# A change to a kernel

A Trainium2 kernel in raw Bass. Each change is traced through the code before it is run; then its result is given, and at the end why.

## The inputs

From the reference program:

~~~python
kernel_name = 'mk_early_fusion_d1_tok_img768_r4_1eea0d'
~~~

The reference program's inputs, by name, type and shape:

~~~text
x: float32 [16, 3, 128, 128]
txt: float32 [16, 32, 192]
L0_tok_patch_w: float32 [192, 3, 16, 16]
L0_tok_patch_b: float32 [192]
L0_tok_ln_g: float32 [192]
L0_tok_ln_b: float32 [192]
L0_tok_qkv_w: float32 [192, 576]
L0_tok_qkv_b: float32 [576]
L0_tok_proj_w: float32 [192, 192]
L0_tok_proj_b: float32 [192]
L0_tok_ff1_w: float32 [192, 768]
L0_tok_ff1_b: float32 [768]
L0_tok_ff2_w: float32 [768, 192]
L0_tok_ff2_b: float32 [192]
L0_attn_ln1_g: float32 [192]
L0_attn_ln1_b: float32 [192]
L0_attn_in_proj_w: float32 [192, 768]
L0_attn_conv_w: float32 [384, 4]
L0_attn_conv_b: float32 [384]
L0_attn_out_proj_w: float32 [384, 192]
L0_attn_ln2_g: float32 [192]
L0_attn_ln2_b: float32 [192]
L0_attn_qkv_w: float32 [192, 576]
L0_attn_qkv_b: float32 [576]
L0_attn_attn_proj_w: float32 [192, 192]
L0_attn_attn_proj_b: float32 [192]
L0_attn_ln3_g: float32 [192]
L0_attn_ln3_b: float32 [192]
L0_attn_ffn1_w: float32 [192, 768]
L0_attn_ffn1_b: float32 [768]
L0_attn_ffn2_w: float32 [768, 192]
L0_attn_ffn2_b: float32 [192]
L0_ffn_qkv_w: float32 [192, 2304]
L0_ffn_qkv_b: float32 [2304]
L0_ffn_q_norm_w: float32 [64]
L0_ffn_q_norm_b: float32 [64]
L0_ffn_k_norm_w: float32 [64]
L0_ffn_k_norm_b: float32 [64]
L0_ffn_wg_w: float32 [192, 10]
L0_ffn_wg0_w: float32 [192, 2]
L0_ffn_wg1_w: float32 [192, 2]
L0_ffn_proj_w: float32 [768, 192]
L0_ffn_proj_b: float32 [192]
~~~

## The kernel

This version passes the check below. Parts that the changes do not touch are left out, as marked.

~~~python
from contextlib import ExitStack
import numpy as np
import concourse.bass as bass
from concourse import mybir
F32 = mybir.dt.float32
ACT = mybir.ActivationFunctionType
ALU = mybir.AluOpType
AX = mybir.AxisListType
I32 = mybir.dt.int32
B, CH, IMG, P = 16, 3, 128, 16
D, F, NH = 192, 768, 12
NI, NT = (IMG // P) ** 2, 32
N = NI + NT
GS = 4
NG = B // GS
HC = 96
TA, TB = GS * NI, GS * N
HD, HD2 = D // NH, 64
DI, KC = 2 * D, 4
TILES_A, TILES_B = TA // 128, TB // 128
KP = CH * P * P // 128
EXPERTS = NH - 2
# ... lines 23 to 27 left out
V128 = {"conv_w": 0, "conv_b": 12, "q_w": 15, "q_b": 16, "k_w": 17, "k_b": 18, "n": 19}
STEPS_TEXT = {
# ... lines 30 to 38 left out
    c_v.0 c_qt.0=T0 c_v.1 c_s.0=T0 c_e.0 c_n.0 c_qk.2=T1 c_qt.1 a_f2.1 c_pt.0 a_h2.1 c_s.1=T0 c_o.0 c_e.1 c_qt.2=T1
    c_n.1 c_v.2 c_s.2=T0 c_e.2 warm.2 c_n.2 c_pt.1=T1 c_s.3 c_o.1 c_n.3 c_e.3 c_pt.2 c_v.3 c_pr.0 c_o.2 c_pt.3
# ... lines 41 to 47 left out
    warm.24 warm.25 b_u.3 warm.26 c_g c_qk.0=T0 c_qk.1=T1 c_v.0 c_qt.0=T0 c_v.1 c_s.0=T0 c_n.0 c_e.0 c_qk.2=T1
    c_qt.1=T0 c_pt.0=T1 c_s.1=T0 warm.27 c_o.0 c_e.1 c_qt.2=T1 c_v.2 warm.28 c_n.1 c_s.2=T0 c_n.2 c_pt.1=T1 c_e.2
    warm.29 c_s.3 c_o.1 c_e.3 c_n.3 c_pt.2 c_v.3 c_pr.0 c_o.2 c_pt.3 c_pr.1 c_o.3 c_pr.2=T1
# ... lines 51 to 64 left out
SLOT_OF = {"a_em": "S", "a_x0": "S", "a_f1": "T", "a_g1": "S", "a_f2": "S", "a_h2": "S", "a_qk": "D", "a_v": "S",
# ... lines 66 to 68 left out
           "b_f2": "T", "c_g": "S", "c_qk": "T", "c_qt": "T", "c_v": "D", "c_s": "T", "c_pt": "T", "c_o": "D",
           "c_pr": "T", "warm": "S"}
READ_BY = {
# ... lines 72 to 78 left out
    "b_q": lambda k: [("b_qT", 1)], "b_k": lambda k: [("b_kT", 1)], "b_v": lambda k: [("b_vB", 1)],
# ... lines 80 to 82 left out
    "c_qt": lambda k: [("c_qkT", k + 1)], "c_v": lambda k: [("c_v", k + 1)], "c_s": lambda k: [("c_sub", k + 1)],
    "c_pt": lambda k: [("c_pT", k + 1)], "c_o": lambda k: [("c_oT", k + 1)],
    "c_pr": lambda k: [("out_tm", k + 1)], "warm": lambda k: [],
}
class PsumFills:
    def __init__(self):
        self.at, self.start, self.per, self.last = {}, {}, {}, {}
        total = dict.fromkeys(("T0", "T1", "S0", "S1"), 0)
        for section in ("first", "loop", "last"):
            self.start[section] = dict(total)
            count = dict.fromkeys(total, 0)
            turn = {"T": 0, "S": 0}
            holder = {}
            for unit in ORDER[section]:
                if unit[0] not in SLOT_OF:
                    continue
                kind = SLOT_OF[unit[0]]
                slot = "S0" if kind == "D" else FIXED_SLOT[section].get(unit, kind + str(turn[kind] % 2))
                if kind != "D":
                    turn[kind] = int(slot[1]) + 1
                taken = ("S0", "S1") if kind == "D" else (slot,)
                before = sorted({holder[bank] for bank in taken if bank in holder})
                for bank in taken:
                    holder[bank] = unit
                count[slot] += 1
                self.at[section, unit] = (slot, before, count[slot])
            self.per[section] = count
            self.last[section] = sorted(set(holder.values()))
            for s in total:
                total[s] += count[s] * (NG - 1 if section == "loop" else 1)
FILLS = PsumFills()
assert FILLS.at["loop", ("b_ht", 0)][0] != FILLS.at["loop", LAST_FILL][0] != FILLS.at["last", ("b_ht", 0)][0]
PER_GROUP = {
    "x_in": 16, "txt_in": 16, "a_emb": 1, "a_stats": 2, "a_mv": 2, "a_root": ROOT_STEPS, "a_xn": 2, "x0T": 2,
    "a_h": 6, "x1T": 2, "a_qT": 1, "a_kT": 1, "a_kB": 4, "a_vB": 1, "a_max": 2, "a_sub": 2, "a_exp": 2, "a_pT": 2,
    "a_rec": 2, "a_on": 2, "a_oT": 2, "x2T": 1, "hT": 2,
    "h_tm": 1, "ln_stats": 12, "ln_mv": 12, "ln_root": 4 * ROOT_STEPS + 1, "ln_u": 12, "y_tm": 3, "lnT": 8,
    "xpad": 1, "sz": 1, "conv": 12, "conv_act": 3, "gate": 3, "x1_tm": 3, "b_qT": 1, "b_kT": 1, "b_kB": 8,
    "b_vB": 1, "b_max": 4, "b_sub": 4, "b_exp": 4, "b_pT": 4, "b_sum": 4, "b_rec": 4, "b_w": 4, "b_oT": 4, "x2_tm": 3,
# ... lines 122 to 128 stand in the diff
            in_proj, out_proj, qkv, attn_proj, ffn1, ffn2, ffn2_b, cqkv, cproj, cproj_b, cgate, out):
    ctx = ExitStack()
    with ctx:
        def sb(name, shape):
            return ctx.enter_context(nc.sbuf_tensor(name, shape, F32))
        def sem(name):
            return ctx.enter_context(nc.semaphore(name))
        w_patch = sb("w_patch", [128, KP, D])
        w_ident = sb("w_ident", [128, 128])
        w_pe = sb("w_pe", [HC, 2, NI])
        w_mask = sb("w_mask", [HC, 6])
        w_prio = sb("w_prio", [N, EXPERTS])
        v96 = sb("v96", [HC, V96["n"]])
        v128 = sb("v128", [128, V128["n"]])
        w_patch_b = sb("w_patch_b", [128, D])
        w_tff1 = sb("w_tff1", [HC + 1, 2, F])
        w_tff2 = sb("w_tff2", [128, F // 128, D])
        w_tqkv = sb("w_tqkv", [HC + 1, 2, 3 * D])
        w_tproj = sb("w_tproj", [HC + 1, 2, D])
        w_in = sb("w_in", [HC, 2, 2 * DI])
        w_out = sb("w_out", [128, DI // 128, D])
        w_qkv = sb("w_qkv", [HC + 1, 2, 3 * D])
        w_proj = sb("w_proj", [HC + 1, 2, D])
        w_ff1 = sb("w_ff1", [HC + 1, 2, F])
        w_ff2 = sb("w_ff2", [128, F // 128, D])
        w_ff2_b = sb("w_ff2_b", [128, D])
        w_cqkv = sb("w_cqkv", [HC + 1, 2, 3 * NH * HD2])
        w_cproj = sb("w_cproj", [128, NH * HD2 // 128, D])
# ... lines 157 to 172 left out
        a_vB = sb("a_vB", [128, GS, NH // 2, 2 * (HD + 1)])
# ... lines 174 to 179 left out
        hT = sb("hT", [HC, 2, GS, N])
# ... lines 181 to 183 left out
        u = sb("u", [128, TILES_B, D])
        bn = sb("bn", [128, TILES_B, 6])
        mv = sb("mv", [128, TILES_B, 2])
        seen = sb("seen", [128, TILES_A + TILES_B])
        root = sb("root", [128, 3, 2 * TILES_B])
        bT = sb("bT", [HC + 1, 2, TB])
        scratch = sb("scratch", [128, DI // 128 * GS * (N + KC - 1) + 2 * DI // 128 * TB])
        n0, n1 = DI // 128 * GS * (N + KC - 1), DI // 128 * TB
        xpad = scratch[:, 0:n0].rearrange("p (c s t) -> p c s t", c=DI // 128, s=GS)
        cv = scratch[:, n0:n0 + n1].rearrange("p (c s t) -> p c s t", c=DI // 128, s=GS)
        sz = scratch[:, n0 + n1:n0 + 2 * n1].rearrange("p (c t) -> p c t", c=DI // 128)
        qkw = 2 * NH * HD2
        sq = scratch[:, 0:qkw]
        qkn = (scratch[:, qkw:2 * qkw], x_in[:, :, :].rearrange("p j t -> p (j t)"))
        heads = sb("heads", [128, 4 * TB + GS * NH * 2 * HD])
        b_qT = heads[0:HC, 0:2 * TB].rearrange("p (c t) -> p c t", c=2)
        b_kT = heads[0:HC, 2 * TB:4 * TB].rearrange("p (c t) -> p c t", c=2)
        b_vB = heads[0:N, 4 * TB:].rearrange("p (s h d) -> p s h d", s=GS, h=NH)
        c_v = heads[0:N, 0:2 * NH * HD2].rearrange("p (b h d) -> p b h d", b=2, h=NH)
        b_kB = sb("b_kB", [128, 2 * 2 * 6 * N])
        b_kBv = b_kB[0:HC, :].rearrange("p (b c h t) -> p b c h t", b=2, c=2, h=6)
        c_oT = b_kB[:, :].rearrange("p (c t) -> p c t", c=NH * HD2 // 128)
        pr = sb("pr", [N, 2, NH * N])
        pT = sb("pT", [N, NH, N])
        smax = sb("smax", [N, 2, NH])
        psum = sb("psum", [N, 2, NH])
        rec = sb("rec", [N, 2, NH])
        gr = sb("gr", [N, 2, NH])
# ... lines 212 to 220 stand in the diff
              "T1": ctx.enter_context(nc.psum_tensor("psT1", [128, 3, 512], F32))}
        psS = ctx.enter_context(nc.psum_tensor("psS", [128, 2, 512], F32))
        S = {name: sem(name) for name in PER_GROUP}
        filled = {s: sem("filled_" + s) for s in ("T0", "T1", "S0", "S1")}
        loads = {n: sem("load_" + n) for n in ("patch", "vec", "tff1", "tff2", "tqkv", "tproj", "in", "out", "qkv",
                                               "proj", "ff1", "ff2", "cqkv", "cproj", "ident")}
        n_loads = {"patch": 1, "vec": 8, "tff1": 1, "tff2": 1, "tqkv": 1, "tproj": 1, "in": 1, "out": 1, "qkv": 1,
                   "proj": 1, "ff1": 1, "ff2": 1, "cqkv": 1, "cproj": 2, "ident": 1}
        s_set = sem("constants_set")
        s_mean = sem("weight_mean")
        s_centred = sem("weight_centred")
        AHEAD = ("out_tm",)
        class Where:
            def __init__(self, section, step, group_a, group_b):
                self.section, self.step, self.a, self.b = section, step, group_a, group_b
        def upto(name, group, k=None):
            return (group + (name in AHEAD)) * PER_GROUP[name] + (PER_GROUP[name] if k is None else k)
        def slot(w, unit):
            s = FILLS.at[w.section, unit][0]
            if s[0] == "T":
                return ps[s]
            return psS[:, :, :] if SLOT_OF[unit[0]] == "D" else psS[:, int(s[1]), :]
        def reads(w, units):
            most = {}
            for unit in units:
                for name, k in READ_BY[unit[0]](unit[1]):
                    most[name] = (max(k, most[name][0]) if name in most else k, w.a if unit[0][0] == "a" else w.b)
            return [(S[name], upto(name, group, k)) for name, (k, group) in most.items()]
        def reads_before(w, unit):
            return reads(w, FILLS.at[w.section, unit][1])
        def fill_count(w, unit):
            s, _, n = FILLS.at[w.section, unit]
            return w.step * FILLS.per[w.section][s] + FILLS.start[w.section][s] + n
        def fill_sem(w, unit):
            return filled[FILLS.at[w.section, unit][0]]
# ... lines 256 to 271 left out
        def col128(name, c=0):
            return v128[:, V128[name] + c:V128[name] + c + 1]
# ... lines 274 to 300 left out
        def _(pe):
# ... lines 302 to 334 left out
            def a_f1(w, j):
# ... lines 336 to 338 left out
                if w.section == "first" and j == 0:
                    pe.wait_ge(loads["tff1"], 16 * n_loads["tff1"])
                    pe.wait_ge(s_set, 1)
# ... lines 342 to 386 left out
            def a_v(w, _):
# ... lines 388 to 390 left out
                wv = w_tqkv[:, :, 2 * D:3 * D].rearrange("p c (n two d) -> p c two n d", two=2, d=HD)
                for s in range(GS):
                    for odd in range(2):
                        chunks(t[64 * odd:64 * odd + NI, s * HC:(s + 1) * HC],
                               lambda kc, k: x1T[0:k, kc, s * NI:(s + 1) * NI], lambda kc, k: wv[0:k, kc, odd],
                               fill_sem(w, ("a_v", 0)) if s == GS - 1 and odd else None)
# ... lines 397 to 472 left out
            def b_in(w, j):
# ... lines 474 to 479 left out
                for c in range(3):
                    f0 = j * DI + c * 128
                    chunks(t[:, c, 0:TB], lambda kc, k: w_in[0:k, kc, f0:f0 + 128], lambda kc, k: bT[0:k, kc, :],
# ... lines 483 to 498 left out
            def b_qk(w, name, f0):
# ... lines 500 to 504 left out
                for c in range(2):
                    chunks(t[0:HC, c, 0:TB], lambda kc, k: w_qkv[0:k, kc, f0 + c * HC:f0 + (c + 1) * HC],
                           lambda kc, k: bT[0:k, kc, :], fill_sem(w, (name, 0)) if c else None)
            def b_v(w, _):
# ... lines 509 to 511 left out
                for s in range(GS):
                    chunks(t[0:N, s // 2, (s % 2) * D:(s % 2 + 1) * D], lambda kc, k: bT[0:k, kc, s * N:(s + 1) * N],
                           lambda kc, k: w_qkv[0:k, kc, 2 * D:3 * D], fill_sem(w, ("b_v", 0)) if s == GS - 1 else None)
# ... lines 515 to 535 left out
            def b_o(w, s):
# ... lines 537 to 540 left out
                pe.wait_ge(S["b_vB"], upto("b_vB", w.b))
                for h in range(NH):
                    c, row = h // 6, h % 6 // 2 * 2 * HD
                    m = pe.matmul(t[row:row + 2 * HD, c * N:(c + 1) * N], b_vB[:, s, h, :], pT[:, h, :],
# ... lines 545 to 556 left out
            def b_f1(w, j):
# ... lines 558 to 562 left out
                for c in range(3):
                    f0 = (3 * j + c) * 128
                    chunks(t[:, c, 0:TB], lambda kc, k: w_ff1[0:k, kc, f0:f0 + 128], lambda kc, k: bT[0:k, kc, :],
# ... lines 566 to 572 left out
            def c_g(w, _):
# ... lines 574 to 579 left out
                for s in range(GS):
                    chunks(t[0:N, s * k14:(s + 1) * k14], lambda kc, k: bT[0:k, kc, s * N:(s + 1) * N],
                           lambda kc, k: w_cgate[0:k, kc, :], fill_sem(w, ("c_g", 0)) if s == GS - 1 else None,
# ... lines 583 to 586 left out
                t = slot(w, ("c_qk", tile))
                pe.wait_ge(s_centred, 2)
                pe.wait_ge(S["lnT"], upto("lnT", w.b, 8))
                for n in range(3):
                    chunks(t[:, n, :], lambda kc, k: bT[0:k, kc, tile * 128:(tile + 1) * 128],
                           lambda kc, k: w_cqkv[0:k, kc, n * 512:(n + 1) * 512],
                           fill_sem(w, ("c_qk", tile)) if n == 2 else None)
            def c_qt(w, tile):
                for sem_read, value in reads_before(w, ("c_qt", tile)):
                    pe.wait_ge(sem_read, value)
                t = slot(w, ("c_qt", tile))
                pe.wait_ge(S["qkn"], upto("qkn", w.b, tile + 1))
                for n in range(NH):
                    m = pe.transpose(t[:, n // 4, (n % 4) * 128:(n % 4 + 1) * 128],
                                     qkn[tile % 2][:, n * 128:(n + 1) * 128], w_ident[:, :])
                m.then_inc(fill_sem(w, ("c_qt", tile)), 1)
            def c_v_(w, s):
                for sem_read, value in reads_before(w, ("c_v", s)):
                    pe.wait_ge(sem_read, value)
                t = slot(w, ("c_v", s))
                half = NH * HD2 // 2
                for n in range(2):
                    f0 = 2 * NH * HD2 + n * half
                    chunks(t[0:N, n, 0:half], lambda kc, k: bT[0:k, kc, s * N:(s + 1) * N],
                           lambda kc, k: w_cqkv[0:k, kc, f0:f0 + half], fill_sem(w, ("c_v", s)) if n else None)
            def c_s(w, s):
                for sem_read, value in reads_before(w, ("c_s", s)):
                    pe.wait_ge(sem_read, value)
# ... lines 615 to 622 stand in the diff
                    pe.wait_ge(sem_read, value)
                pe.wait_ge(S["c_w"], upto("c_w", w.b, s + 1))
                turn_p(w, ("c_pt", s), s)
            def c_o(w, s):
                for sem_read, value in reads_before(w, ("c_o", s)):
                    pe.wait_ge(sem_read, value)
                t = slot(w, ("c_o", s))
                pe.wait_ge(S["c_pT"], upto("c_pT", w.b, s + 1))
                pe.wait_ge(S["c_v"], upto("c_v", w.b, min(s + 2, GS)))
# ... lines 632 to 638 stand in the diff
                    pe.wait_ge(sem_read, value)
                pe.wait_ge(S["c_oT"], upto("c_oT", w.b, samples_of(tile)))
                tm_product(w, ("c_pr", tile), c_oT, w_cproj, NH * HD2 // 128)
            def warm(w, k):
                for sem_read, value in reads_before(w, ("warm", k)):
                    pe.wait_ge(sem_read, value)
                t = slot(w, ("warm", k))
                if w.section == "first":
                    pe.wait_ge(loads["ident"], 16 * n_loads["ident"])
                m = pe.matmul(t[:, 0:2 * D], w_ident[:, :], w_patch[:, 0:2, :], start=True, stop=True)
                m.then_inc(fill_sem(w, ("warm", k)), 1)
            sections(pe, {"warm": warm, "a_em": a_em, "a_x0": a_x0, "a_f1": a_f1, "a_g1": a_g1, "a_h2": a_h2,
                          "a_f2": a_f2, "a_qk": a_qk, "a_v": a_v, "a_s": a_s,
                          "a_pt": a_pt, "a_o": a_o, "a_ot": a_ot, "a_pr": a_pr, "b_ht": b_ht, "b_u": b_u,
                          "b_in": b_in, "b_out": b_out, "b_q": lambda w, n: b_qk(w, "b_q", 0),
                          "b_k": lambda w, n: b_qk(w, "b_k", D), "b_v": b_v, "b_s": b_s, "b_pt": b_pt, "b_o": b_o,
                          "b_pr": b_pr, "b_f1": b_f1, "b_f2": b_f2, "c_g": c_g, "c_qk": c_qk,
                          "c_qt": c_qt, "c_v": c_v_, "c_s": c_s, "c_pt": c_pt, "c_o": c_o,
                          "c_pr": c_pr}, at_end=all_read)
        @block.scalar
        def _(act):
            act.wait_ge(s_set, 1)
            act.wait_ge(loads["vec"], 16 * n_loads["vec"])
            def a_f1(w, j):
                act.wait_ge(fill_sem(w, ("a_f1", j)), fill_count(w, ("a_f1", j)))
                t = slot(w, ("a_f1", j))
                for n in range(2):
                    act.activation(a_h[:, 2 * n:2 * n + 2, :], t[:, n, :].rearrange("p (c t) -> p c t", c=2),
# ... lines 667 to 679 left out
            def a_v(w, _):
                act.wait_ge(fill_sem(w, ("a_v", 0)), fill_count(w, ("a_v", 0)))
                t = slot(w, ("a_v", 0))
                for odd in range(2):
                    r = slice(64 * odd, 64 * odd + 64)
                    src = t[r, 0:GS * HC].rearrange("p (s n d) -> p s n d", s=GS, d=HD)
                    m = act.activation(a_vB[r, :, :, odd * (HD + 1):odd * (HD + 1) + HD], src, ACT.Copy)
                m.then_inc(S["a_vB"], 1)
            def a_e(w, t2):
                act.wait_ge(S["a_sub"], upto("a_sub", w.a, t2 + 1))
                act.activation(a_p[:, t2, :], a_p[:, t2, :], ACT.Exp, scale=HD ** -0.5).then_inc(S["a_exp"], 1)
# ... lines 691 to 712 left out
            def b_u(w, n):
                act.wait_ge(fill_sem(w, ("b_u", n)), fill_count(w, ("b_u", n)))
                t = slot(w, ("b_u", n))
                if n < 3:
                    act.activation(bT[0:HC, 0, :], t[0:HC, 0, 0:TB], ACT.Identity, scale=col96(f"ln{n + 1}_g", 0),
                                   bias=col96(f"ln{n + 1}_b", 0))\
                       .then_inc(S["lnT"], 1)
                else:
                    act.activation(bT[0:HC, 0, :], t[0:HC, 0, 0:TB], ACT.Copy)\
                       .then_inc(S["lnT"], 1)
            def b_in(w, j):
                act.wait_ge(fill_sem(w, ("b_in", j)), fill_count(w, ("b_in", j)))
                t = slot(w, ("b_in", j))
                if j == 0:
                    for c in range(3):
                        m = act.activation(xpad[:, c, :, KC - 1:], t[:, c, 0:TB].rearrange("p (s t) -> p s t", s=GS),
# ... lines 729 to 731 left out
                act.activation(sz, t[:, :, 0:TB], ACT.Silu).then_inc(S["sz"], 1)
# ... lines 733 to 735 left out
            def b_q(w, _):
                act.wait_ge(fill_sem(w, ("b_q", 0)), fill_count(w, ("b_q", 0)))
                t = slot(w, ("b_q", 0))
                act.activation(b_qT, t[0:HC, 0:2, 0:TB], ACT.Copy)\
                   .then_inc(S["b_qT"], 1)
            def b_v(w, _):
                act.wait_ge(fill_sem(w, ("b_v", 0)), fill_count(w, ("b_v", 0)))
                t = slot(w, ("b_v", 0))
                for n in range(2):
                    pairs = b_vB[:, 2 * n:2 * n + 2].rearrange("p s (j two) (half d) -> p (s j) (two half) d",
                                                               two=2, half=2)
                    m = act.activation(pairs[:, :, 0:4:3, :],
                                       t[0:N, n, 0:2 * D].rearrange("p (n two d) -> p n two d", two=2, d=HD), ACT.Copy)
                m.then_inc(S["b_vB"], 1)
            def numerators(w, stage, s, head):
                act.wait_ge(S[stage + "_sub"], upto(stage + "_sub", w.b, s + 1))
                act.activation(pr[:, s % 2, :], pr[:, s % 2, :], ACT.Exp, scale=head ** -0.5)\
                   .then_inc(S[stage + "_exp"], 1)
            def turned(w, stage, s):
                act.wait_ge(fill_sem(w, (stage + "_pt", s)), fill_count(w, (stage + "_pt", s)))
                t = slot(w, (stage + "_pt", s))
                act.activation(pT[:, :, :].rearrange("p (b h) t -> p b (h t)", b=3), t[0:N, :, 0:4 * N], ACT.Copy)\
                   .then_inc(S[stage + "_pT"], 1)
            def b_o(w, s):
                act.wait_ge(fill_sem(w, ("b_o", s)), fill_count(w, ("b_o", s)))
                t = slot(w, ("b_o", s))
                act.activation(bT[0:HC, :, s * N:(s + 1) * N], t[0:HC, 0:2 * N].rearrange("p (c t) -> p c t", c=2),
                               ACT.Copy).then_inc(S["b_oT"], 1)
            def b_f1(w, j):
                act.wait_ge(fill_sem(w, ("b_f1", j)), fill_count(w, ("b_f1", j)))
                t = slot(w, ("b_f1", j))
                act.activation(b_h[:, 3 * j:3 * j + 3, :], t[:, :, 0:TB], ACT.Gelu)\
                   .then_inc(S["b_h"], 1)
            def c_g(w, _):
                act.wait_ge(S["g_step"], upto("g_step", w.b, 4))
                act.activation(gsm[:, 1], gsm[:, 1], ACT.Exp).then_inc(S["g_exp"], 1)
            def c_qk(w, tile):
                act.wait_ge(fill_sem(w, ("c_qk", tile)), fill_count(w, ("c_qk", tile)))
                t = slot(w, ("c_qk", tile))
                if tile > 0:
                    act.wait_ge(S["ss"], upto("ss", w.b, tile))
                act.activation(sq.rearrange("p (b n) -> p b n", b=3), t[:, :, :], ACT.Square).then_inc(S["sq"], 1)
                if tile == 2:
                    act.wait_ge(fill_sem(w, ("c_qt", 0)), fill_count(w, ("c_qt", 0)))
                act.activation(qkn[tile % 2].rearrange("p (b n) -> p b n", b=3), t[:, :, :], ACT.Copy)\
                   .then_inc(S["qk_raw"], 1)
            def c_qt(w, tile):
                act.wait_ge(fill_sem(w, ("c_qt", tile)), fill_count(w, ("c_qt", tile)))
                t = slot(w, ("c_qt", tile))
# ... lines 785 to 795 stand in the diff
                if s >= 2:
                    act.wait_ge(S["c_oT"], upto("c_oT", w.b, s - 1))
                half = NH * HD2 // 2
                act.activation(c_v[:, s % 2, :, :].rearrange("p (b h) d -> p b h d", b=2),
                               t[0:N, :, 0:half].rearrange("p b (h d) -> p b h d", d=HD2), ACT.Copy)\
                   .then_inc(S["c_v"], 1)
            def c_o(w, s):
                act.wait_ge(fill_sem(w, ("c_o", s)), fill_count(w, ("c_o", s)))
                t = slot(w, ("c_o", s))
                act.activation(c_oT[:, :, s * N:(s + 1) * N].rearrange("p (b n) t -> p b n t", b=2),
                               t[:, :, 0:3 * N].rearrange("p b (n t) -> p b n t", t=N), ACT.Copy)\
                   .then_inc(S["c_oT"], 1)
            sections(act, {"a_f1": a_f1, "a_g1": a_g1, "a_qk": a_qk, "a_v": a_v, "a_e": a_e, "a_pt": a_pt,
                           "a_ot": a_ot, "b_ht": b_ht, "b_u": b_u, "b_in": b_in, "b_q": b_q,
                           "b_v": b_v, "b_e": lambda w, s: numerators(w, "b", s, HD),
                           "b_pt": lambda w, s: turned(w, "b", s), "b_o": b_o, "b_f1": b_f1,
                           "c_qk": c_qk, "c_qt": c_qt, "c_v": c_v_, "c_g": c_g,
                           "c_e": lambda w, s: numerators(w, "c", s, HD2), "c_pt": lambda w, s: turned(w, "c", s),
                           "c_o": c_o})
        @block.vector
        def _(dve):
# ... lines 817 to 824 stand in the diff
                m = dve.memset(a_vB[64 * odd:64 * odd + 64, :, :, c:c + 1], 1.0)
            m.then_inc(s_set, 1)
            dve.wait_ge(loads["vec"], 16 * n_loads["vec"])
            for c in range(2):
                dve.tensor_scalar(w_pe[:, c, :], w_pe[:, c, :], col96("tok_b", c), None, ALU.add).then_inc(s_set, 1)
            dve.wait_ge(s_set, 4)
            def inverse_root(tile, n, name, group, done, starts):
                x, y, t = (tile[:, r, 0:n] for r in range(3))
                count = [done]
                def ordered(ins):
                    ins.then_inc(S[name], 1)
                    count[0] += 1
                    dve.wait_ge(S[name], upto(name, group, count[0]))
                for start in starts:
                    ordered(start())
                ordered(dve.tensor_scalar(y.bitcast(I32), x.bitcast(I32), 1, None, ALU.logical_shift_right))
                ordered(dve.tensor_scalar(y.bitcast(I32), y.bitcast(I32), -1.0, float(ROOT_SEED), ALU.mult, ALU.add))
                for _ in range(ROOT_ROUNDS):
                    ordered(dve.tensor_tensor(t, y, y, ALU.mult))
                    ordered(dve.scalar_tensor_tensor(out=t, in0=t, scalar=-0.5, in1=x, op0=ALU.mult, op1=ALU.mult))
                    ordered(dve.scalar_tensor_tensor(out=y, in0=t, scalar=1.5, in1=y, op0=ALU.add, op1=ALU.mult))
            def a_en(w, _):
                dve.wait_ge(fill_sem(w, ("a_em", 0)), fill_count(w, ("a_em", 0)))
                t = slot(w, ("a_em", 0))
                pb = w_patch_b[:, :].unsqueeze(1).to_broadcast([128, TILES_A, D])
                dve.tensor_tensor(a_emb[:, :, :], t[:, 0:TILES_A * D].rearrange("p (n d) -> p n d", n=TILES_A), pb,
                                  ALU.add)\
                   .then_inc(S["a_emb"], 1)
# ... lines 853 to 862 left out
                for n in range(TILES_A):
                    dve.tensor_scalar(a_emb[:, n, :], a_emb[:, n, :], a_mv[:, n, 0:1], a_root[:, 1, n:n + 1],
                                      ALU.subtract, ALU.mult).then_inc(S["a_xn"], 1)
            def a_x0(w, _):
                dve.wait_ge(fill_sem(w, ("a_x0", 0)), fill_count(w, ("a_x0", 0)))
                t = slot(w, ("a_x0", 0)).rearrange("p (c s t) -> p c s t", c=2, s=GS)
                for c in range(2):
                    pe_c = w_pe[:, c, :].unsqueeze(1).to_broadcast([HC, GS, NI])
                    m = dve.scalar_tensor_tensor(out=x0T[0:HC, c, :].rearrange("p (s t) -> p s t", s=GS),
                                                 in0=t[0:HC, c], scalar=col96("tok_g", c), in1=pe_c, op0=ALU.mult,
                                                 op1=ALU.add).then_inc(S["x0T"], 1)
            def a_f2_chunk(w, name, j, c):
# ... lines 875 to 878 left out
                else:
                    dve.scalar_tensor_tensor(
                        out=hT[:, c, :, 0:NI], in0=t.rearrange("p (s t) -> p s t", s=GS),
                        scalar=col96("tok_ff2_b", c), in1=x2T[0:HC, c, :].rearrange("p (s t) -> p s t", s=GS),
                        op0=ALU.add, op1=ALU.add).then_inc(S["hT"], 1)
            def a_s(w, t2):
# ... lines 885 to 889 left out
                mb = a_max[:, t2, :].rearrange("p (b h) -> p b h", b=2).unsqueeze(3).to_broadcast([128, 2, 6, NI])
                dve.tensor_tensor(a_p[:, t2, :].rearrange("p (b h k) -> p b h k", b=2, k=NI), t, mb, ALU.subtract)\
                   .then_inc(S["a_sub"], 1)
            def a_o(w, t2):
# ... lines 894 to 897 left out
                dve.tensor_tensor(a_on[:, :].rearrange("p (h d) -> p h d", h=NH), t[:, :, 0:HD],
                                  a_rec[:, t2, :].unsqueeze(2).to_broadcast([128, NH, HD]), ALU.mult)\
# ... lines 900 to 913 left out
            def deviations(w, n):
                one = lambda: dve.tensor_scalar(root[:, 0, 0:TILES_B], mv[:, :, 1], EPS, None, ALU.add)
                both = lambda: dve.tensor_scalar(root[:, 0, TILES_B:2 * TILES_B], mv[:, :, 1], 1.0 + EPS, EPS * EPS,
                                                 ALU.mult, ALU.add)
                inverse_root(root, TILES_B * (1 if n else 2), "ln_root", w.b, n * ROOT_STEPS + (1 if n else 0),
                             [one] if n else [one, both])
            def normalise(w, n, src, scale):
                for tile in range(TILES_B):
                    dve.tensor_scalar(u[:, tile, :], src[:, tile, :], mv[:, tile, 0:1], scale[:, tile:tile + 1],
                                      ALU.subtract, ALU.mult).then_inc(S["ln_u"], 1)
            def b_ht(w, _):
# ... lines 925 to 932 left out
                for tile in range(TILES_B):
                    dve.tensor_scalar(xr[:, tile, :], h_tm[:, tile, :], mv[:, tile, 0:1], root[:, 1, tile:tile + 1],
                                      ALU.subtract, ALU.mult).then_inc(S["y_tm"], 1)
            def b_u(w, n):
                dve.wait_ge(fill_sem(w, ("b_u", n)), fill_count(w, ("b_u", n)))
                t = slot(w, ("b_u", n))
                if n < 3:
                    dve.tensor_scalar(bT[0:HC, 1, :], t[0:HC, 1, 0:TB], col96(f"ln{n + 1}_g", 1),
                                      col96(f"ln{n + 1}_b", 1), ALU.mult, ALU.add)\
                       .then_inc(S["lnT"], 1)
                else:
                    dve.tensor_copy(bT[0:HC, 1, :], t[0:HC, 1, 0:TB])\
                       .then_inc(S["lnT"], 1)
            def b_in(w, j):
# ... lines 947 to 952 left out
                for n in range(KC):
                    tap = KC - 1 - n
                    for c in range(3):
                        src = xpad[:, c, :, tap:tap + N]
                        if n == 0:
                            m = dve.tensor_scalar(cv[:, c], src, col128("conv_w", c * KC + tap), col128("conv_b", c),
                                                  ALU.mult, ALU.add)
                        else:
                            dve.wait_ge(S["conv"], upto("conv", w.b, 3 * (n - 1) + c + 1))
                            m = dve.scalar_tensor_tensor(out=cv[:, c], in0=src, scalar=col128("conv_w", c * KC + tap),
                                                         in1=cv[:, c], op0=ALU.mult, op1=ALU.add)
                        m.then_inc(S["conv"], 1)
                dve.wait_ge(S["sz"], upto("sz", w.b))
                for c in range(3):
                    dve.wait_ge(S["conv_act"], upto("conv_act", w.b, c + 1))
                    dve.tensor_tensor(cv[:, c], cv[:, c], sz[:, c, :].rearrange("p (s t) -> p s t", s=GS), ALU.mult)\
# ... lines 969 to 978 left out
                if unit[1] == TILES_B - 1:
                    moments(w, n)
                    deviations(w, n)
                    normalise(w, n, x, root[:, 1, 0:TILES_B])
            def b_out(w, tile):
                dve.wait_ge(S["y_tm"], upto("y_tm", w.b, tile + 1))
                sum_and_norm(w, ("b_out", tile), "x1_tm", xr, 1)
            def b_k(w, _):
                dve.wait_ge(fill_sem(w, ("b_k", 0)), fill_count(w, ("b_k", 0)))
                t = slot(w, ("b_k", 0))
                dve.tensor_copy(b_kT, t[0:HC, 0:2, 0:TB])\
                   .then_inc(S["b_kT"], 1)
            def less_max(w, stage, s):
                dve.wait_ge(fill_sem(w, (stage + "_s", s)), fill_count(w, (stage + "_s", s)))
                t = slot(w, (stage + "_s", s))[0:N, :, 0:4 * N].rearrange("p b (h k) -> p b h k", k=N)
                mx = smax[:, s % 2, :].rearrange("p (b h) -> p b h", b=3)
                dve.tensor_reduce(mx, t, AX.X, ALU.max).then_inc(S[stage + "_max"], 1)
                dve.wait_ge(S[stage + "_max"], upto(stage + "_max", w.b, s + 1))
                dve.tensor_tensor(pr[:, s % 2, :].rearrange("p (b h k) -> p b h k", b=3, k=N), t,
                                  mx.unsqueeze(3).to_broadcast([N, 3, 4, N]), ALU.subtract)\
                   .then_inc(S[stage + "_sub"], 1)
            def weights(w, stage, s):
                e = pr[:, s % 2, :].rearrange("p (h k) -> p h k", k=N)
                dve.wait_ge(S[stage + "_exp"], upto(stage + "_exp", w.b, s + 1))
                dve.tensor_reduce(psum[:, s % 2, :], e, AX.X, ALU.add).then_inc(S[stage + "_sum"], 1)
                dve.wait_ge(S[stage + "_sum"], upto(stage + "_sum", w.b, s + 1))
                dve.reciprocal(rec[:, s % 2, :], psum[:, s % 2, :]).then_inc(S[stage + "_rec"], 1)
                dve.wait_ge(S[stage + "_rec"], upto(stage + "_rec", w.b, s + 1))
# ... lines 1007 to 1013 stand in the diff
                dve.tensor_tensor(e, e, factor[:, s % 2, :].unsqueeze(2).to_broadcast([N, NH, N]), ALU.mult)\
                   .then_inc(S[stage + "_w"], 1)
            def b_pr(w, tile):
                sum_and_norm(w, ("b_pr", tile), "x2_tm", xr, 2)
            def b_f2(w, tile):
                dve.wait_ge(S["hx"], upto("hx", w.b))
                sum_and_norm(w, ("b_f2", tile), "h2_tm", hx, 3)
            def c_g(w, _):
                dve.wait_ge(fill_sem(w, ("c_g", 0)), fill_count(w, ("c_g", 0)))
                t = slot(w, ("c_g", 0))[0:N, 0:GS * (EXPERTS + 4)].rearrange("p (s k) -> p s k", s=GS)
                step = [0]
                def ordered(ins):
                    ins.then_inc(S["g_step"], 1)
                    step[0] += 1
                    dve.wait_ge(S["g_step"], upto("g_step", w.b, step[0]))
                def rows(n, lo, hi):
                    return gsm[:, n, :, lo:hi]
                def spread(ap, k):
                    return ap.to_broadcast([N, GS, k])
                pairs = lambda n, at: gsm[:, n, :, at:at + 4].rearrange("p s (a b) -> p s a b", b=2)
                E_ = EXPERTS
                mx = rows(0, 0, 1)
                mx2 = gsm[:, 0, :, 1:3]
                ordered(dve.tensor_reduce(gsm[:, 0, :, 0], t[:, :, 0:E_], AX.X, ALU.max))
                ordered(dve.tensor_reduce(mx2, t[:, :, E_:E_ + 4].rearrange("p s (a b) -> p s a b", b=2), AX.X, ALU.max))
                ordered(dve.tensor_tensor(rows(1, 0, E_), t[:, :, 0:E_], spread(mx, E_), ALU.subtract))
                m = dve.tensor_tensor(pairs(1, E_), t[:, :, E_:E_ + 4].rearrange("p s (a b) -> p s a b", b=2),
                                      mx2.unsqueeze(3).to_broadcast([N, GS, 2, 2]), ALU.subtract)
                ordered(m)
                dve.wait_ge(S["g_exp"], upto("g_exp", w.b))
                e = rows(1, 0, E_)
                prio_b = w_prio[:, :].unsqueeze(1).to_broadcast([N, GS, E_])
                def first_of_largest(values, n):
                    top = gsm[:, n, :, 0:1]
                    ordered(dve.tensor_reduce(gsm[:, n, :, 0], values, AX.X, ALU.max))
                    ordered(dve.tensor_tensor(rows(n + 1, 0, E_), values, spread(top, E_), ALU.is_equal))
                    ordered(dve.tensor_tensor(rows(n + 1, 0, E_), rows(n + 1, 0, E_), prio_b, ALU.mult))
                    ordered(dve.tensor_reduce(gsm[:, n, :, 1], rows(n + 1, 0, E_), AX.X, ALU.max))
                    ordered(dve.tensor_tensor(rows(n + 2, 0, E_), rows(n + 1, 0, E_), spread(gsm[:, n, :, 1:2], E_),
                                              ALU.is_equal))
                first_of_largest(e, 2)
                ordered(dve.scalar_tensor_tensor(out=rows(5, 0, E_), in0=rows(4, 0, E_), scalar=-2.0, in1=e,
                                                 op0=ALU.mult, op1=ALU.add))
                first_of_largest(rows(5, 0, E_), 6)
                ordered(dve.tensor_tensor(rows(9, 0, E_), rows(4, 0, E_), rows(8, 0, E_), ALU.add))
                ordered(dve.tensor_tensor(rows(9, 0, E_), rows(9, 0, E_), e, ALU.mult))
                ordered(dve.tensor_reduce(gsm[:, 10, :, 0], rows(9, 0, E_), AX.X, ALU.add))
                ordered(dve.tensor_reduce(gsm[:, 10, :, 1:3], pairs(1, E_), AX.X, ALU.add))
                ordered(dve.reciprocal(gsm[:, 11, :, 0:3], gsm[:, 10, :, 0:3]))
                ordered(dve.tensor_tensor(gsm[:, 10, :, 4:6], rows(1, E_, E_ + 2), spread(gsm[:, 11, :, 1:2], 2),
                                          ALU.mult))
                ordered(dve.scalar_tensor_tensor(out=gsm[:, 10, :, 6], in0=gsm[:, 10, :, 4], scalar=4.0,
# ... lines 1066 to 1074 stand in the diff
                dve.wait_ge(S["sq"], upto("sq", w.b, tile + 1))
                dve.tensor_reduce(ss[:, :], sq.rearrange("p (h d) -> p h d", d=HD2), AX.X, ALU.add)\
                   .then_inc(S["ss"], 1)
                dve.wait_ge(S["ss"], upto("ss", w.b, tile + 1))
                inverse_root(qk_root, 2 * NH, "qk_root", w.b, tile * ROOT_STEPS, [
                    lambda: dve.tensor_scalar(qk_root[:, 0, :], ss[:, :], 1.0 / HD2, EPS, ALU.mult, ALU.add)])
                dve.wait_ge(S["qk_raw"], upto("qk_raw", w.b, tile + 1))
                qk = qkn[tile % 2].rearrange("p (h d) -> p h d", d=HD2)
                dve.tensor_tensor(qk, qk, qk_root[:, 1, :].unsqueeze(2).to_broadcast([128, 2 * NH, HD2]), ALU.mult)\
                   .then_inc(S["qkn"], 1)
            def c_pr(w, tile):
                dve.wait_ge(S["h2b"], upto("h2b", w.b))
                residual(w, ("c_pr", tile), "out_tm", hx, h_tm)
            def centre_weights():
                dve.wait_ge(loads["cqkv"], 16 * n_loads["cqkv"])
                for kc, k in ((0, HC + 1), (1, HC)):
                    wv = w_cqkv[0:k, kc, 0:qkw].rearrange("p (h d) -> p h d", d=HD2)
                    dve.tensor_reduce(w_mean[0:k, kc, :], wv, AX.X, ALU.add).then_inc(s_mean, 1)
                    dve.wait_ge(s_mean, kc + 1)
                    dve.scalar_tensor_tensor(out=wv, in0=w_mean[0:k, kc, :].unsqueeze(2).to_broadcast([k, 2 * NH, HD2]),
                                             scalar=-1.0 / HD2, in1=wv, op0=ALU.mult, op1=ALU.add)\
                       .then_inc(s_centred, 1)
            sections(dve, {"a_en": a_en, "a_x0": a_x0, "a_f2": lambda w, j: a_f2_chunk(w, "a_f2", j, 0),
                           "a_h2": lambda w, j: a_f2_chunk(w, "a_h2", j, 1), "a_s": a_s, "a_o": a_o,
                           "a_pr": a_pr, "b_ht": b_ht, "b_u": b_u, "b_in": b_in, "b_out": b_out, "b_k": b_k,
                           "b_s": lambda w, s: less_max(w, "b", s), "b_n": lambda w, s: weights(w, "b", s),
                           "b_pr": b_pr, "b_f2": b_f2,
                           "c_g": c_g, "c_qk": c_qk, "c_s": lambda w, s: less_max(w, "c", s),
# ... lines 1103 to 1106 left out
        def _(pool):
            pool.wait_ge(loads["vec"], 16 * n_loads["vec"])
            def spread(out_ap, in_ap, k):
                return pool.tensor_tensor(out_ap, in_ap.unsqueeze(1).to_broadcast([HC, 6, k]),
                                          w_mask[:, :].unsqueeze(2).to_broadcast([HC, 6, k]), ALU.mult)
            def a_s(w, t2):
# ... lines 1113 to 1116 left out
                for c in range(2):
                    spread(a_kB[:, c], a_kT[:, c, t2 * 128:(t2 + 1) * 128], 128).then_inc(S["a_kB"], 1)
            def b_s(w, s):
# ... lines 1120 to 1123 left out
                for c in range(2):
                    spread(b_kBv[:, s % 2, c], b_kT[:, c, s * N:(s + 1) * N], N).then_inc(S["b_kB"], 1)
            def b_pr(w, tile):
# ... lines 1127 to 1130 left out
                bias = w_ff2_b[:, :].unsqueeze(1).to_broadcast([128, TILES_B, D])
                pool.tensor_tensor(hx[:, :, :], xr[:, :, :], h_tm[:, :, :], ALU.add).then_inc(S["hx"], 1)
                pool.wait_ge(S["hx"], upto("hx", w.b, 1))
                pool.tensor_tensor(hx[:, :, :], hx[:, :, :], bias, ALU.add).then_inc(S["hx"], 1)
            def b_f2(w, tile):
# ... lines 1136 to 1138 left out
                bias = w_cproj_b[:, :].unsqueeze(1).to_broadcast([128, TILES_B, D])
                pool.tensor_tensor(h_tm[:, :, :], hx[:, :, :], bias, ALU.add).then_inc(S["h2b"], 1)
# ... lines 1141 to 1149 left out
def chunked(a, rows):
    return np.ascontiguousarray(a.reshape(-1, rows, a.shape[-1]).transpose(1, 0, 2))
def with_bias(a, b):
    row = np.stack([b, np.zeros_like(b)])[None]
    return np.ascontiguousarray(np.concatenate([chunked(a, HC), row], axis=0))
def kernel(**inputs):
# ... lines 1156 to 1160 left out
    rows = lambda b: np.ascontiguousarray(np.broadcast_to(b, (128, D)))
    pix = v["x"].reshape(NG, GS, CH, IMG // P, P, IMG // P, P).transpose(0, 2, 4, 6, 1, 3, 5)
    arrays = {
        "xT": pix.reshape(NG, KP, 128, TA).transpose(0, 2, 1, 3),
        "txtT": v["txt"].reshape(NG, GS, NT, 2, HC).transpose(0, 4, 3, 1, 2),
# ... lines 1166 to 1177 left out
        "patch_b": rows(tok("patch_b")),
# ... lines 1179 to 1188 left out
        "ffn2_b": rows(att("ffn2_b")),
        "cqkv": with_bias(ffn("qkv_w"), ffn("qkv_b")),
        "cproj": chunked(ffn("proj_w"), 128),
        "cproj_b": rows(ffn("proj_b")),
# ... lines 1193 to 1202 left out
~~~

## The check

Each version is built for the chip and then run in the instruction-level simulator with its race detector on. The run must end, and the outputs must be finite and agree with the reference within bounds. A version can fail by a data race, a semaphore race, a deadlock, NaN or inf, wrong values, a read of memory that it has not written, or a refusal by the build. The simulator fills memory that was never written with NaN and refuses most reads of bytes that still belong to an earlier tile.

## Change 1, to the kernel above

~~~diff
--- before.py
+++ after.py
@@ -122,7 +122,7 @@
     "hx": 2, "b_h": 2, "h2_tm": 3, "h2b": 1,
     "g_step": 23, "g_exp": 1, "gates": 2, "sq": 3, "qk_raw": 3, "ss": 3, "qk_root": 3 * ROOT_STEPS,
     "qkn": 3,
-    "c_qkT": 3, "c_v": 4, "c_max": 4, "c_sub": 4, "c_exp": 4, "c_pT": 4, "c_sum": 4, "c_rec": 4, "c_gr": 4,
+    "c_qkT": 3, "c_v": 4, "c_mid": 4, "c_max": 4, "c_sub": 4, "c_exp": 4, "c_pT": 4, "c_sum": 4, "c_rec": 4, "c_gr": 4,
     "c_w": 4, "c_oT": 4, "out_tm": 3, "out_dma": 16, "pad": 1,
 }
 def program(nc, xT, txtT, patchT, ident, peT, mask, prio, vec96, vec128, patch_b, tok_ff1, tok_ff2, tok_qkv, tok_proj,
@@ -212,9 +212,9 @@
         b_wide = sb("b_wide", [128, F // 128 * TB])
         b_h = b_wide[:, :].rearrange("p (c t) -> p c t", t=TB)
         c_qT = b_h
-        c_kB = sb("c_kB", [128, NH // 2, 2, TB])
+        c_kT = sb("c_kT", [128, NH // 2, TB])
         gsm = sb("gsm", [N, 12, GS, EXPERTS + 4])
-        gates = sb("gates", [N, GS, NH])
+        gates = sb("gates", [N, GS, 2, NH // 2])
         ss = sb("ss", [128, 2 * NH])
         qk_root = sb("qk_root", [128, 3, 2 * NH])
         ps = {"T0": ctx.enter_context(nc.psum_tensor("psT0", [128, 3, 512], F32)),
@@ -615,8 +615,14 @@
                 t = slot(w, ("c_s", s))
                 pe.wait_ge(S["c_qkT"], upto("c_qkT", w.b, ((s + 1) * N - 1) // 128 + 1))
                 for n in range(NH // 2):
-                    m = pe.matmul(t[0:N, n // 2, (n % 2) * 2 * N:(n % 2 + 1) * 2 * N], c_qT[:, n, s * N:(s + 1) * N],
-                                  c_kB[:, n, :, s * N:(s + 1) * N], start=True, stop=True)
+                    for odd in (1, 0):
+                        r, at = slice(HD2 * odd, HD2 * odd + HD2), odd * (NH // 2) + n
+                        if at == 4:
+                            pe.wait_ge(S["c_mid"], upto("c_mid", w.b, s + 1))
+                        m = pe.matmul(t[0:N, at // 4, (at % 4) * N:(at % 4 + 1) * N], c_qT[r, n, s * N:(s + 1) * N],
+                                      c_kT[r, n, s * N:(s + 1) * N], start=True, stop=True)
+                        if at == 7:
+                            m.then_inc(S["c_mid"], 1)
                 m.then_inc(fill_sem(w, ("c_s", s)), 1)
             def c_pt(w, s):
                 for sem_read, value in reads_before(w, ("c_pt", s)):
@@ -632,7 +638,7 @@
                 for h in range(NH):
                     n, row = h // 2, h % 2 * HD2
                     m = pe.matmul(t[row:row + HD2, n // 3, (n % 3) * N:(n % 3 + 1) * N], c_v[:, s % 2, h, :],
-                                  pT[:, h, :], start=True, stop=True)
+                                  pT[:, h % 2 * (NH // 2) + n, :], start=True, stop=True)
                 m.then_inc(fill_sem(w, ("c_o", s)), 1)
             def c_pr(w, tile):
                 for sem_read, value in reads_before(w, ("c_pr", tile)):
@@ -785,11 +791,8 @@
                 tv = t[:, :, :].rearrange("p b (n t) -> p (b n) t", t=128)
                 cols = slice(tile * 128, (tile + 1) * 128)
                 act.activation(c_qT[:, :, cols], tv[:, 0:6, :], ACT.Identity, scale=col128("q_w"), bias=col128("q_b"))
-                for par in range(2):
-                    r = slice(64 * par, 64 * par + 64)
-                    m = act.activation(c_kB[r, :, par, cols], tv[r, 6:12, :], ACT.Identity, scale=col128("k_w")[r, :],
-                                       bias=col128("k_b")[r, :])
-                m.then_inc(S["c_qkT"], 1)
+                act.activation(c_kT[:, :, cols], tv[:, 6:12, :], ACT.Identity, scale=col128("k_w"),
+                               bias=col128("k_b")).then_inc(S["c_qkT"], 1)
             def c_v_(w, s):
                 act.wait_ge(fill_sem(w, ("c_v", s)), fill_count(w, ("c_v", s)))
                 t = slot(w, ("c_v", s))
@@ -817,8 +820,7 @@
             for t in (x0T, x1T, x2T, a_oT, bT):
                 dve.memset(t[HC:HC + 1, 0, :], 1.0)
             dve.memset(a_vB[:, :, :, :], 0.0)
-            dve.memset(b_vB[:, :, :, :], 0.0)
-            dve.memset(c_kB[:, :, :, :], 0.0).then_inc(s_set, 1)
+            dve.memset(b_vB[:, :, :, :], 0.0).then_inc(s_set, 1)
             dve.wait_ge(s_set, 1)
             for odd in range(2):
                 c = odd * (HD + 1) + HD
@@ -1007,7 +1009,8 @@
                 factor = rec
                 if stage == "c":
                     dve.wait_ge(S["gates"], upto("gates", w.b))
-                    dve.tensor_tensor(gr[:, s % 2, :], rec[:, s % 2, :], gates[:, s, :], ALU.mult)\
+                    dve.tensor_tensor(gr[:, s % 2, :], rec[:, s % 2, :],
+                                      gates[:, s].rearrange("p o n -> p (o n)"), ALU.mult)\
                        .then_inc(S["c_gr"], 1)
                     dve.wait_ge(S["c_gr"], upto("c_gr", w.b, s + 1))
                     factor = gr
@@ -1066,9 +1069,10 @@
                                                  in1=gsm[:, 11, :, 2], op0=ALU.mult, op1=ALU.mult))
                 ordered(dve.scalar_tensor_tensor(out=gsm[:, 10, :, 7], in0=gsm[:, 10, :, 5], scalar=4.0,
                                                  in1=gsm[:, 11, :, 0], op0=ALU.mult, op1=ALU.mult))
-                dve.tensor_tensor(gates[:, :, 0:2], rows(1, E_ + 2, E_ + 4), spread(gsm[:, 10, :, 6:7], 2), ALU.mult)\
+                dve.tensor_tensor(gates[:, :, :, 0], rows(1, E_ + 2, E_ + 4), spread(gsm[:, 10, :, 6:7], 2), ALU.mult)\
                    .then_inc(S["gates"], 1)
-                dve.tensor_tensor(gates[:, :, 2:NH], rows(9, 0, E_), spread(gsm[:, 10, :, 7:8], E_), ALU.mult)\
+                dve.tensor_tensor(gates[:, :, :, 1:], rows(9, 0, E_).rearrange("p s (n two) -> p s two n", two=2),
+                                  gsm[:, 10, :, 7:8].unsqueeze(3).to_broadcast([N, GS, 2, E_ // 2]), ALU.mult)\
                    .then_inc(S["gates"], 1)
                 assert step[0] == PER_GROUP["g_step"], step[0]
             def c_qk(w, tile):
~~~

### Trace

1. The hunks in order.
- PER_GROUP gains `"c_mid": 4`, so `S` gains one semaphore.
- `c_kB` [128, 6, 2, TB] becomes `c_kT` [128, 6, TB]. `gates` becomes [N, GS, 2, 6].
- PE `c_s`: six 128-row matmuls become twelve 64-row ones, with a self-wait on `c_mid`. Banks of slot T.
- PE `c_o`: the `pT` index is permuted.
- ACT `c_qt`: two half-partition writes become one full write, which increments `c_qkT`.
- DVE setup: the `c_kB` memset goes, and `s_set` moves to the `b_vB` memset.
- DVE `weights`: `gates[:, s]` is flattened as (o n).
- DVE `c_g`: two gate products write the new layout.

2. Sizes. NI = 64, N = 96, TB = 384, NH = 12 and HD2 = 64. `c_kB` took 6·2·384·4 = 18432 bytes per partition and `c_kT` takes 9216, so space shrinks. `gates` keeps 48 elements per partition.

3. PE `c_s` by hand, with `at = odd*6 + n` and bank `at // 4`:
- n=0: at 6 (rows 64-127, bank 1), at 0 (rows 0-63, bank 0).
- n=1: at 7 (bank 1, increments `c_mid`), at 1 (bank 0).
- n=2: at 8 (bank 2), at 2 (bank 0).
- n=3: at 9 (bank 2), at 3 (bank 0).
- n=4: at 10 (bank 2), then the `c_mid` wait and at 4 (rows 0-63, bank 1).
- n=5: at 11 (bank 2), at 5 (bank 1, increments the fill semaphore).
Column offsets are (at % 4)·96, so the last ends at 384, inside the 512 of a bank. All twelve blocks that DVE reads as `[0:N, :, 0:4 * N]` are written.

4. Do two row tiles write one bank at the same time? The Trainium skill (PSUM page) says that two TensorE writes from different row tiles of one tiling mode into one bank and quadrant collide. Bank 0 gets only rows 0-63 (at 0 to 3). Bank 2 gets only rows 64-127 (at 8 to 11). Bank 1 is mixed: at 6 and 7 from the upper tile, at 4 and 5 from the lower. The line `pe.wait_ge(S["c_mid"], upto("c_mid", w.b, s + 1))` stands before at 4, and the increment is attached to matmul at 7 itself, hence fires on its completion. At 6 is earlier in the queue, from the same row tile. At 5 follows at 4. The mixed bank is ordered.

5. Are the semaphore's values right? One increment per `c_s`, samples 0 to 3 in order, four per group. First section, w.b = 0: s=0 waits for 1, s=3 for 4. With w.b = 2 and s=1 the wait is 8+2 = 10, and ten increments stand before it. Last group, w.b = 3, s=3: 16, after sixteen. Only PE increments it, and each value is reached by exactly the preceding at 7. That increment is two trips earlier in program order, so no cycle arises.

6. Does the fill increment on at 5 cover at 11, which is in the other row tile and in bank 2? The Trainium skill (TensorE page) states that matmuls start and complete in program order, concurrent tiles included, and calls a single increment on the last one sound. DVE waits on the fill before `tensor_reduce`. The next fill of this slot goes through `reads_before`, which for `c_s` names `c_sub` at k+1, behind the fill. The preceding holder is likewise read out before at 6 starts. Full-height matmuls of neighbouring units therefore never share a bank with an open row tile of `c_s`.

7. Written bits: every product has `start=True, stop=True` and no group accumulates over several matmuls. Clearing a bank's bits leaves finished data in place.

8. Operand legality. Both `c_qT[r, n, ...]` and `c_kT[r, n, ...]` start at partition 64 or 0 and span 64 rows, matching a legal row tile position. The output starts at partition 0 with 96 rows. Each writes 96 columns into one bank.

9. Are the `c_kT` bytes written before they are read? `act.activation(c_kT[:, :, cols], tv[:, 6:12, :], ...)` writes all 128 partitions and all six blocks for 128 columns. PE waits for `c_qkT` at ((s+1)·96−1)//128+1: s=0 gives 1, s=1 gives 2, s=2 gives 3, s=3 gives 3. Sample 1 covers columns 96 to 191, in tiles 0 and 1, both counted. The increment follows the `c_qT` write on ACT's strict FIFO. The zeros of `c_kB` existed only to mask the other head; the 64-row contraction excludes it, so the removed memset has no remaining reader.

10. Overwrite by the next group: ACT `c_qt` waits for its fill, which PE issues after `c_s.3` of the previous group and which completes after it in matmul order. This covers `c_kT`.

11. `s_set`: the first increment now sits on the `b_vB` memset, the last of that row; then `a_vB` gives 1 and `w_pe` gives 2. The total remains 4, so `dve.wait_ge(s_set, 4)` is met.

12. Head order. The q transposes place head 2n in rows 0-63 and head 2n+1 in rows 64-127 of block n, k alike. Position 6·odd + n thus holds head 2n + odd. `less_max` and the sums act per position, and `turned` keeps block order; the body of `turn_p` is left out, but it is shared with stage b and unchanged. In `c_o`, h=0 reads 0, h=1 reads 6, h=5 reads 6+2 = 8 and h=11 reads 11. Each matches the score position while `c_v` and the output row still use h.

13. Gates. `gates[:, :, :, 0]` takes the two shared values: o=0 is head 0, o=1 is head 1. Expert e goes to head e+2; "(n two) -> two n" puts e=0 at [0, 1] (head 2), e=3 at [1, 2] (head 5) and e=9 at [1, 5] (head 11). Shapes are [96, 4, 2, 5] on all three operands. `(o n)` of `gates[:, s]` gives position 6o+n, matching `rec`. Three free dimensions per operand also occur in `less_max`'s `tensor_tensor`. Both products still increment `gates`, making 2.

14. Weighing: the riskiest new access is the lower-tile write of at 4 into bank 1 after the upper-tile writes of at 6 and 7. The `c_mid` wait closes it on every trip. The permutation agrees in scores, gates and `pT`. What remains is the unseen body of `turn_p` and the builder's handling of the row tiles. The forecast is a pass.

Verdict before the run: it passes the check (chance of passing: 90 in 100).

### Result

The version passed the check. It also gave the right result on a Trainium2 chip.

## Why change 1 passed

A near version failed with a data race:

~~~text
PsumBankConflict: PSUM bank conflict (core 0): PE WRITE(psT0) and the earlier PE WRITE(psT0) both use PSUM bank 1, partitions 0-31, and nothing orders them: the earlier instruction is PE instruction #531 and engine PE is only synchronized with PE instructions through #523. PSUM collision: two Tensor Engine matmuls from different row tiles (stationary operands at SBUF partitions 64 and 0, tiling mode 64x128) write the same PSUM bank quadrant (partitions 0-95 and 0-95) without ordering. The PE array runs different row tiles of one tiling mode concurrently; on trn2 this is NRT error 1004 (PSUM_COLLISION) at 4 or more fp32 columns per matmul and silently wrong sums at 1-2 columns.
[cut]
~~~

From that version to this one:

~~~diff
--- before.py
+++ after.py
@@ -123,5 +123,5 @@
     "g_step": 23, "g_exp": 1, "gates": 2, "sq": 3, "qk_raw": 3, "ss": 3, "qk_root": 3 * ROOT_STEPS,
     "qkn": 3,
-    "c_qkT": 3, "c_v": 4, "c_max": 4, "c_sub": 4, "c_exp": 4, "c_pT": 4, "c_sum": 4, "c_rec": 4, "c_gr": 4,
+    "c_qkT": 3, "c_v": 4, "c_mid": 4, "c_max": 4, "c_sub": 4, "c_exp": 4, "c_pT": 4, "c_sum": 4, "c_rec": 4, "c_gr": 4,
     "c_w": 4, "c_oT": 4, "out_tm": 3, "out_dma": 16, "pad": 1,
 }
@@ -616,8 +616,12 @@
                 pe.wait_ge(S["c_qkT"], upto("c_qkT", w.b, ((s + 1) * N - 1) // 128 + 1))
                 for n in range(NH // 2):
-                    for odd in range(2):
+                    for odd in (1, 0):
                         r, at = slice(HD2 * odd, HD2 * odd + HD2), odd * (NH // 2) + n
+                        if at == 4:
+                            pe.wait_ge(S["c_mid"], upto("c_mid", w.b, s + 1))
                         m = pe.matmul(t[0:N, at // 4, (at % 4) * N:(at % 4 + 1) * N], c_qT[r, n, s * N:(s + 1) * N],
                                       c_kT[r, n, s * N:(s + 1) * N], start=True, stop=True)
+                        if at == 7:
+                            m.then_inc(S["c_mid"], 1)
                 m.then_inc(fill_sem(w, ("c_s", s)), 1)
             def c_pt(w, s):
~~~

The riskiest place is bank 1 of the score slot in PE `c_s`. With `at = odd * (NH // 2) + n` and bank `at // 4`, bank 0 holds positions 0 to 3 (rows 0-63) and bank 2 holds 8 to 11 (rows 64-127). Bank 1 holds 6 and 7 from the upper row tile and 4 and 5 from the lower.

The Trainium skill (PSUM page) gives the rule: TensorE writes from different row tiles of one tiling mode into one bank and quadrant collide unless software orders them. Queue order is not enough there.

The line `if at == 7: m.then_inc(S["c_mid"], 1)` signals on the completion of the last upper write to bank 1. `pe.wait_ge(S["c_mid"], upto("c_mid", w.b, s + 1))` holds position 4 until then. Position 6 precedes 7 in the same tile, and matmuls complete in order.

The near version had neither line. Its message names two PE writes to `psT0` bank 1, with operands at partitions 64 and 0. The pair is likely position 4 against 6 or 7, since only bank 1 mixes tiles. It also ran `for odd in range(2)`; whether the turned order `(1, 0)` was needed as well is not run.

Dropping the zero padding of `c_kB` is sound because 64-row contractions leave out the other head. `pT` and `gates` follow the same parity-first order.

The trace in hindsight. The forecast was right, and for the right cause; step 4 decided it, with step 3 giving the bank map. Step 5 is false where it says the increment is "two trips earlier in program order": position 7 is issued at n=1 and position 4 at n=4, three trips later. The conclusion that no cycle arises stands. Step 5 also places w.b = 0 in the "First section". The loop section runs `NG - 1` = 3 times and the last section once, which already makes the four groups of `c_s`, so w.b = 0 is the loop's first trip. Its wait values recount: 1 to 4 at w.b = 0, 10 at w.b = 2, s = 1, and 16 at the end. Step 12 rested on the left-out body of `turn_p`; the check's pass settles that doubt for the values, and also the doubt over the builder accepting the row tiles. The chip run gave the right result too.

To carry over. When a full-height matmul is split into matmuls on different row tiles, map each output to its PSUM bank and quadrant and, for every bank and quadrant that two row tiles of one tiling mode write, look for a wait on the completion of the first tile's last write there, or an explicit drain, before the other tile writes.
